# A change to a kernel

A Trainium2 kernel in raw Bass for eight cores. Each change is traced through the code before it is run; then its result is given, and at the end why.

## The inputs

From the reference program:

~~~python
kernel_name = 'mk_seq_postln_d1_jaxref_1024_0453b4'
def setup_inputs(seed: int = 0):
    np.random.seed(seed)
    _w = jnp.asarray
    def _L0_attn_setup():
        import jax, jax.numpy as jnp
        import numpy as np
        D_MODEL = 1024
        N_HEADS = 16
        D_LATENT = 256
        HEAD_DIM = D_MODEL // N_HEADS
        def apply_rope(x):
            B, T, H, D = x.shape
            inv_freq = 1.0 / 10000.0 ** (jnp.arange(0, D, 2, dtype=jnp.float32) / D)
            t = jnp.arange(T, dtype=jnp.float32)
            freqs = t[:, None] * inv_freq[None, :]
            sin_f = jnp.sin(freqs)[None, :, None, :]
            cos_f = jnp.cos(freqs)[None, :, None, :]
            x1, x2 = jnp.split(x, 2, axis=-1)
            return jnp.concatenate([x1 * cos_f - x2 * sin_f, x1 * sin_f + x2 * cos_f], axis=-1)
        key = jax.random.key(seed)
        ks = jax.random.split(key, 10)
        B, T = (4, 4096)
        s = lambda fan_in: 1.0 / np.sqrt(fan_in)
        return {'x': jax.random.normal(ks[0], (B, T, D_MODEL), dtype=jnp.float32), 'Wq': jax.random.normal(ks[1], (D_MODEL, D_MODEL), dtype=jnp.float32) * s(D_MODEL), 'bq': jnp.zeros((D_MODEL,), jnp.float32), 'Wdown': jax.random.normal(ks[2], (D_MODEL, D_LATENT), dtype=jnp.float32) * s(D_MODEL), 'bdown': jnp.zeros((D_LATENT,), jnp.float32), 'Wup': jax.random.normal(ks[3], (D_LATENT, 2 * D_MODEL), dtype=jnp.float32) * s(D_LATENT), 'bup': jnp.zeros((2 * D_MODEL,), jnp.float32), 'Wout': jax.random.normal(ks[4], (D_MODEL, D_MODEL), dtype=jnp.float32) * s(D_MODEL), 'bout': jnp.zeros((D_MODEL,), jnp.float32)}
    _L0_attn_in = _L0_attn_setup()
    def _L0_ffn_setup():
        import jax, jax.numpy as jnp
        import numpy as np
        DIM = 1024
        HIDDEN = 3072
        SCALE = 1.0 / 127.0
        def _dequant(w_int, dtype):
            return w_int.astype(dtype) * jnp.asarray(SCALE, dtype)
        key = jax.random.key(seed)
        k_x, k_g, k_u, k_d = jax.random.split(key, 4)
        x = jax.random.normal(k_x, (4, 2048, DIM), dtype=jnp.float32)
        w_gate = jax.random.randint(k_g, (HIDDEN, DIM), -127, 128, dtype=jnp.int32)
        w_up = jax.random.randint(k_u, (HIDDEN, DIM), -127, 128, dtype=jnp.int32)
        w_down = jax.random.randint(k_d, (DIM, HIDDEN), -127, 128, dtype=jnp.int32)
        return {'x': x, 'w_gate': w_gate, 'w_up': w_up, 'w_down': w_down}
    _L0_ffn_in = _L0_ffn_setup()
    _d = {
        "L0_attn_x": _L0_attn_in["x"],
        "L0_attn_Wq": _L0_attn_in["Wq"],
        "L0_attn_bq": _L0_attn_in["bq"],
        "L0_attn_Wdown": _L0_attn_in["Wdown"],
        "L0_attn_bdown": _L0_attn_in["bdown"],
        "L0_attn_Wup": _L0_attn_in["Wup"],
        "L0_attn_bup": _L0_attn_in["bup"],
        "L0_attn_Wout": _L0_attn_in["Wout"],
        "L0_attn_bout": _L0_attn_in["bout"],
        "L0_ffn_w_gate": _L0_ffn_in["w_gate"],
        "L0_ffn_w_up": _L0_ffn_in["w_up"],
        "L0_ffn_w_down": _L0_ffn_in["w_down"],
    }
    _x0 = _d["L0_attn_x"]
    _d["L0_attn_x"] = jax.random.normal(jax.random.fold_in(jax.random.key(seed), 1), (4, 8192, 1024), dtype=_x0.dtype)
    del _x0
    return _d
~~~

## The kernel

This version passes the check below. Parts that the changes do not touch are left out, as marked.

~~~python
import contextlib
import itertools
import numpy as np
import ml_dtypes
import concourse.bass as bass
import concourse.mybir as mybir
from concourse.bass_utils import run_bass_kernel_spmd
F32 = mybir.dt.float32
BF16 = mybir.dt.bfloat16
I32 = mybir.dt.int32
AF = mybir.ActivationFunctionType
ALU = mybir.AluOpType
AX = mybir.AxisListType
NCORES = 8
D = 1024
NH = 16
HD = 64
DL = 256
FF = 3072
TPC = 4096
ST = 512
NST = TPC // ST
NCH = TPC // 128
NB = 4
NM = FF // 128
EPS = 1e-5
SCL_FF = 1.0 / (127.0 * 127.0)
FIRST = ["L0", "L1"] + [f"K{j}" for j in range(8)] + [f"Q{j}" for j in range(8)]
VALUES = [f"V{m}{n}" for m in range(4) for n in range(2)]
PART = {
    (0, 0): ["L0", "L1", "V00"], (0, 1): ["Q0", "V01"],
# ... lines 32 to 35 left out
PART0 = {
    (0, 0): VALUES, (0, 1): [],
    (1, 0): ["L0", "L1"], (1, 1): ["V00", "V01", "V10", "V11", "Q0", "Q1"],
    (2, 0): ["V20", "V21", "V30", "V31", "Q2"], (2, 1): ["K0", "K1", "K2", "Q3"],
    (3, 0): ["Q4", "K3", "Q5"], (3, 1): ["K4", "K5", "Q6", "K6", "Q7", "K7"],
}
LEAD = 5
def on_act(s, u):
    return {"L": 1, "V": 0, "Q": 2, "K": 0 if s and u in ("K5", "K7") else 2}[u[0]]
def on_dve(s, u):
    return {"L": 0, "V": 1, "Q": 0, "K": 2 - on_act(s, u)}[u[0]]
def build_units():
    units = [(0, u) for u in FIRST]
    span = {}
    for s in range(1, NST):
        for c in range(4):
            for part in range(2):
                a = len(units)
                units += [(0 if s == 1 and c == 0 else s, u) for u in (PART0 if s == 1 else PART)[c, part]]
                span[s - 1, c, part] = (a, len(units))
    act = list(itertools.accumulate(on_act(s, u) for s, u in units))
    dve = list(itertools.accumulate(on_dve(s, u) for s, u in units))
    return units, span, act, dve
def build_nc():
    nc = bass.Bass("TRN2", target_bir_lowering=False)
    xt_d = nc.dram_tensor("xt", [NST, 128, 8 * ST], F32, kind="ExternalInput")
    xr_d = nc.dram_tensor("xr", [TPC, D], F32, kind="ExternalInput")
    wq_d = nc.dram_tensor("wq", [128, 8192], F32, kind="ExternalInput")
    wd_d = nc.dram_tensor("wd", [128, 2048], F32, kind="ExternalInput")
    wupk_d = nc.dram_tensor("wupk", [128, 2048], F32, kind="ExternalInput")
    wupv_d = nc.dram_tensor("wupv", [128, 2048], F32, kind="ExternalInput")
    wout_d = nc.dram_tensor("wout", [128, 8192], F32, kind="ExternalInput")
    wgu_d = nc.dram_tensor("wgu", [NM, 128, 2048], I32, kind="ExternalInput")
    wdn_d = nc.dram_tensor("wdn", [128, NM * 1024], I32, kind="ExternalInput")
    bias_d = nc.dram_tensor("bias", [128, 37], F32, kind="ExternalInput")
    bv_d = nc.dram_tensor("bv", [128, 1024], F32, kind="ExternalInput")
    bo_d = nc.dram_tensor("bo", [128, 1024], F32, kind="ExternalInput")
    odd_d = nc.dram_tensor("odd", [128, 16], I32, kind="ExternalInput")
    y_d = nc.dram_tensor("y", [TPC, D], F32, kind="ExternalOutput")
    v_s = [nc.dram_tensor(f"v_s{i}", [128, 4096], BF16) for i in range(2)]
    x1_s = nc.dram_tensor("x1_s", [TPC, D], BF16)
    wgu_s = nc.dram_tensor("wgu_s", [NM, 128, 2048], BF16)
    units, span, act_upto, dve_upto = build_units()
    NU = len(units)
    place = {(s, u): n for n, (s, u) in enumerate(units)}
    done = [max(place[s, u] for u in FIRST) for s in range(NST)]
# ... lines 82 to 84 left out
    late = contextlib.ExitStack()
    early = contextlib.ExitStack()
    stage = contextlib.ExitStack()
    with ctx:
        def sb(name, shape, dt, where=ctx):
            return where.enter_context(nc.sbuf_tensor(name, shape, dt))
        def sem(name):
            return ctx.enter_context(nc.semaphore(name))
        bias = sb("bias_sb", [128, 37], F32)
        bq, bk, bl, parity = bias[:, 0:16], bias[:, 16:32], bias[:, 32:34], bias[:, 34:36]
# ... lines 95 to 98 left out
        rstd = [sb(f"rstd{i}", [128, 1], F32) for i in range(2)]
        ve = [sb(f"ve{i}", [128, 1], F32) for i in range(2)]
        nmr = [sb(f"nmr{i}", [128, 1], F32) for i in range(2)]
        wgu = [sb(f"wgu{i}", [128, 2048], BF16) for i in range(4)]
        x1t0 = sb("x1t0", [128, 8 * 1024], BF16)
        sil = [sb(f"sil{i}", [128, 512], BF16) for i in range(4)]
        th = [sb(f"th{i}", [128, 512], F32) for i in range(2)]
        qh0 = sb("qh0", [128, 4096], BF16, late)
        kh0 = sb("kh0", [128, 4096], BF16, late)
        xt_f = sb("xt_f", [128, 4096], F32, stage)
        wd_f = sb("wd_f", [128, 2048], F32, stage)
        wupk_f = sb("wupk_f", [128, 2048], F32, stage)
        wq_f = sb("wq_f", [128, 8192], F32, stage)
        stage.close()
        wout = sb("wout_sb", [128, 8192], BF16, late)
        vg = [sb(f"vg{i}", [128, 4096], BF16, late) for i in range(2)]
        xb = [sb(f"xb{i}", [128, 1024], F32, late) for i in range(4)]
        qh = [qh0, sb("qh1", [128, 4096], BF16, late)]
        kh = [kh0, sb("kh1", [128, 4096], BF16, late)]
# ... lines 118 to 124 left out
        pt = [sb(f"pt{i}", [128, 512], BF16, late) for i in range(2)]
        zb = [sb(f"zb{i}", [128, 2048], BF16, late) for i in range(2)]
        ot = [sb(f"ot{i}", [128, 1024], BF16, late) for i in range(2)]
        x1b = [sb(f"x1b{i}", [128, 1024], BF16, late) for i in range(2)]
        bo = sb("bo_sb", [128, 1024], F32, late)
        wq = sb("wq_sb", [128, 8192], BF16, early)
        wd = sb("wd_sb", [128, 2048], BF16, early)
        wupk = sb("wupk_sb", [128, 2048], BF16, early)
        wupv = sb("wupv_sb", [128, 2048], BF16, early)
        bv = sb("bv_sb", [128, 1024], F32, early)
        xt = [sb(f"xt{i}", [128, 8 * ST], BF16, early) for i in range(2)]
        lat = sb("lat", [128, 2 * ST], BF16, early)
        vst = sb("vst", [128, 4096], BF16, early)
# ... lines 138 to 147 left out
        sp_ = ctx.enter_context(nc.psum_tensor("sp", [128, 2048], F32))
        pj = [ctx.enter_context(nc.psum_tensor(f"pj{i}", [128, 512], F32)) for i in range(4)]
        c_ld, bv_ld, bo_ld = sem("c_ld"), sem("bv_ld"), sem("bo_ld")
        xt0_ld = [sem(f"xt0_ld{c}") for c in range(8)]
        wd_ld, wk_ld = [sem(f"wd_ld{i}") for i in range(2)], [sem(f"wk_ld{i}") for i in range(2)]
        wq_ld = [sem(f"wq_ld{j}") for j in range(8)]
        wv_ld, wo_ld = sem("wv_ld"), sem("wo_ld")
        xt_ld = [sem(f"xt_ld{i}") for i in range(2)]
        xr_ld = [sem(f"xr_ld{i}") for i in range(4)]
        v_st, v_ld = sem("v_st"), [sem(f"v_ld{i}") for i in range(2)]
# ... lines 158 to 161 left out
        x1t_ld = [sem(f"x1t_ld{i}") for i in range(2)]
        x1r_ld = [sem(f"x1r_ld{i}") for i in range(3)]
        y_st = [sem(f"y_st{i}") for i in range(3)]
        dve_cast = sem("dve_cast")
        pe_ring, pe_s, pe_av, pe_o = sem("pe_ring"), sem("pe_s"), sem("pe_av"), sem("pe_o")
        act_ring, dve_ring = sem("act_ring"), sem("dve_ring")
        act_pk, dve_pk, dve_max, dve_sub = sem("act_pk"), sem("dve_pk"), sem("dve_max"), sem("dve_sub")
        act_exp, dve_sum, dve_rec, dve_wz = sem("act_exp"), sem("dve_sum"), sem("dve_rec"), sem("dve_wz")
        pool_pr, dve_pt, dve_z, act_ot = sem("pool_pr"), sem("dve_pt"), sem("dve_z"), sem("act_ot")
        pool_zero, pool_xb = sem("pool_zero"), sem("pool_xb")
# ... lines 172 to 174 left out
        dve_h, pe_dn, dve_r2, act_y = sem("dve_h"), sem("pe_dn"), sem("dve_r2"), sem("act_y")
        spg = sp_[:, :].rearrange("p (n c t) -> p n c t", n=16, t=2)
        def sync_prog(sp):
            sp.dma_start(wd_f[:, 0:1024], wd_d[:, 0:1024]).then_inc(wd_ld[0], 16)
            for c in range(8):
                sp.dma_start(xt_f[:, c * ST:(c + 1) * ST], xt_d[0, :, c * ST:(c + 1) * ST]).then_inc(xt0_ld[c], 16)
            sp.dma_start(wd_f[:, 1024:2048], wd_d[:, 1024:2048]).then_inc(wd_ld[1], 16)
            for i in range(2):
                sp.dma_start(wupk_f[:, 1024 * i:1024 * (i + 1)],
                             wupk_d[:, 1024 * i:1024 * (i + 1)]).then_inc(wk_ld[i], 16)
            for j in range(8):
                sp.dma_start(wq_f[:, j * 1024:(j + 1) * 1024], wq_d[:, j * 1024:(j + 1) * 1024]).then_inc(wq_ld[j], 16)
            def rows(j):
                sp.dma_start(xb[j % 4][:, :], xr_d[128 * j:128 * (j + 1), :]).then_inc(xr_ld[j % 4], 16)
            def values_out(s):
                sp.wait_ge(dve_ring, dve_upto[vdone[s]])
                sp.dma_start(v_s[s % 2][:, :], vst[:, :]).then_inc(v_st, 16)
            def values_in(s):
                sp.wait_ge(v_st, 16 * (s + 1))
                if s >= 2:
                    sp.wait_ge(pe_av, 8 * (s - 1))
                sp.dma_start(vg[s % 2][:, :].rearrange("p (i e) -> p i e", i=16),
                             bass.AP(v_s[s % 2], 0, [[256, 128], [32768, 16], [1, 256]])).then_inc(v_ld[s % 2], 16)
            def gate_up(n):
                sp.dma_start(wgu[n % 4][:, :], wgu_s[n % NM, :, :]).then_inc(wgu_ld[n % 4], 16)
            sp.wait_ge(dve_cast, 20)
            for j in range(4):
                rows(j)
            values_out(0)
            values_in(0)
            for k in range(NCH + 3):
                s, c = divmod(k, 4)
                if c == 3 and s + 1 < NST:
# ... lines 208 to 213 left out
                        x1_st[(k - 3) % 2], 16)
                    if k + 1 < NCH:
                        rows(k + 1)
                if k == 13:
                    sp.wait_ge(x1_st[0], 16 * 4)
                    sp.wait_ge(x1_st[1], 16 * 4)
                    x1_block(sp, 0)
# ... lines 221 to 251 left out
        def x1_block(sp, b):
            if b >= 2:
                sp.wait_ge(pe_gu, 4 * NM * (b - 1))
            for q in range(2):
                t0 = 1024 * b + 512 * q
                sp.dma_start_transpose(
                    x1t[b % 2][:, :].rearrange("p (c t) -> p c t", c=8)[:, :, 512 * q:512 * q + 512],
                    x1_s[t0:t0 + 512, :]).then_inc(x1t_ld[b % 2], 16)
        def y_store(sp, n):
            sp.wait_ge(act_y, n + 1)
            sp.dma_start(y_d[128 * n:128 * (n + 1), :], yb[n % 3][:, :]).then_inc(y_st[n % 3], 16)
        def gpsimd_prog(gp):
            gp.memset(zb[0][:, :], 0.0).then_inc(pool_zero, 1)
            gp.memset(zb[1][:, :], 0.0).then_inc(pool_zero, 1)
            gp.wait_ge(dve_cast, 17)
            gp.dma_start(wupv[:, :], wupv_d[:, :]).then_inc(wv_ld, 16)
            gp.dma_start(bv[:, :], bv_d[:, :]).then_inc(bv_ld, 16)
            gp.dma_start(xt[1][:, :], xt_d[1, :, :]).then_inc(xt_ld[1], 16)
            gp.dma_start(bo[:, :], bo_d[:, :]).then_inc(bo_ld, 16)
            gp.dma_start(wout[:, :], wout_d[:, :]).then_inc(wo_ld, 16)
            gp.wait_ge(c_ld, 32)
            def norm(j):
                gp.wait_ge(dve_mv, j + 1)
                if j >= 2:
                    if j - 2 < NCH:
                        gp.wait_ge(act_x1, j - 1)
                    else:
                        gp.wait_ge(act_y, j - 1 - NCH)
                gp.tensor_scalar_add(ve[j % 2][:, :], mv[j % 2][:, 1:2], EPS).then_inc(pool_ve, 1)
                gp.wait_ge(pool_ve, j + 1)
                gp.tensor_tensor(rstd[j % 2][:, :], ve[j % 2][:, :], mhalf, ALU.pow).then_inc(pool_rs, 1)
                gp.wait_ge(pool_rs, j + 1)
                gp.tensor_scalar(nmr[j % 2][:, :], mv[j % 2][:, 0:1], -1.0, rstd[j % 2][:, :],
                                 ALU.mult, ALU.mult).then_inc(pool_nm, 1)
            for k in range(NCH + 3):
                s, c = divmod(k, 4)
                if k < NCH and c == 0 and s + 2 < NST:
                    gp.wait_ge(pe_ring, xdone[s] + 1)
                    gp.dma_start(xt[s % 2][:, :], xt_d[s + 2, :, :]).then_inc(xt_ld[s % 2], 16)
                if 2 <= k < 2 + NM:
                    gp.dma_start(wgu_s[k - 2, :, :], wgu_d[k - 2, :, :]).then_inc(wgu_cv, 16)
                if k >= 3:
                    norm(k - 3)
                if k < NCH:
                    gp.wait_ge(dve_wz, k + 1)
                    if k >= 2:
                        gp.wait_ge(dve_pt, k - 1)
                    gp.tensor_mul(
                        pr[k % 2][:, :].rearrange("p (n t g) -> p n t g", n=16, t=2),
                        ex[k % 2][:, :].rearrange("p (n g) -> p n g", n=16).unsqueeze(2).broadcast_to([128, 16, 2, 16]),
                        wz[k % 2][:, :].rearrange("p (n t) -> p n t", n=16).unsqueeze(3).broadcast_to([128, 16, 2, 16]),
                    ).then_inc(pool_pr, 1)
                    if k == 0:
                        gp.wait_ge(bo_ld, 16)
                    gp.wait_ge(xr_ld[k % 4], 16 * (k // 4 + 1))
                    gp.tensor_add(xb[k % 4][:, :], xb[k % 4][:, :], bo[:, :]).then_inc(pool_xb, 1)
            gp.wait_ge(pe_o, 2 * NCH)
            gp.wait_ge(act_x1, NCH)
            gp.wait_ge(x1_st[0], 16 * (NCH // 2))
            gp.wait_ge(x1_st[1], 16 * (NCH // 2))
            for i in range(12):
                gp.wait_ge(pe_gu, 4 * (LEAD + i))
                gp.dma_start(wdn[:, 2048 * i:2048 * (i + 1)], wdn_d[:, 2048 * i:2048 * (i + 1)]).then_inc(wdn_ld, 16)
            for j in range(NCH, 2 * NCH):
                norm(j)
        banks = [[sp_[:, 512 * i:512 * (i + 1)] for i in range(4)], [p[:, :] for p in pj]]
        def tensor_prog(pe):
            def unit(n):
                s, u = units[n]
                out = pj[n % 4]
                if n >= 4:
                    pe.wait_ge(act_ring, act_upto[n - 4])
                    if dve_upto[n - 4]:
                        pe.wait_ge(dve_ring, dve_upto[n - 4])
                if u == "L0" and s:
                    pe.wait_ge(xt_ld[s % 2], 16 * ((s + 1) // 2 if s % 2 else s // 2))
                if u[0] == "L":
                    m = int(u[1])
                    if s == 0 and m == 1:
                        pe.wait_ge(dve_cast, 10)
                    for c in range(8):
                        if s == 0 and m == 0:
                            pe.wait_ge(dve_cast, c + 2)
                        mm = pe.matmul(out[:, :], wd[:, m * 1024 + c * 128:m * 1024 + (c + 1) * 128],
                                       xt[s % 2][:, c * ST:(c + 1) * ST], start=(c == 0), stop=(c == 7))
                elif u[0] == "V":
                    m, half = int(u[1]), int(u[2])
                    pe.wait_ge(act_ring, act_upto[place[s, "L1"]])
                    if s == 0:
                        pe.wait_ge(wv_ld, 16)
                    for c in range(2):
                        mm = pe.matmul(out[:, :], lat[:, c * ST + m * 128:c * ST + (m + 1) * 128],
                                       wupv[:, c * 1024 + half * 512:c * 1024 + (half + 1) * 512],
                                       start=(c == 0), stop=(c == 1))
                else:
                    j, nc_ = int(u[1]), 8 if u[0] == "Q" else 2
                    w, src = (wq, xt[s % 2]) if u[0] == "Q" else (wupk, lat)
                    if s == 0:
                        pe.wait_ge(dve_cast, 13 + j if u[0] == "Q" else 11 + j // 4)
                    if u[0] == "K":
                        pe.wait_ge(act_ring, act_upto[place[s, "L1"]])
                    for par in range(2):
                        for c in range(nc_):
                            x4 = src[:, c * ST:(c + 1) * ST].rearrange("p (k z r) -> p z k r", k=4, z=2)
                            a = (j * nc_ + c) * 128 + 64 * par
                            for z in range(2):
                                mm = pe.matmul(out[64 * z:64 * z + 64, 256 * par:256 * (par + 1)], w[:, a:a + 64],
                                               x4[:, z], start=(c == 0), stop=(c == nc_ - 1))
                mm.then_inc(pe_ring, 1)
            def gate_up(n, i, bank):
                up, t = divmod(i, 2)
                for c in range(8):
                    mm = pe.matmul(bank[i], wgu[n % 4][:, up * 1024 + c * 128:up * 1024 + (c + 1) * 128],
                                   x1t[n // NM % 2][:, c * 1024 + 512 * t:c * 1024 + 512 * (t + 1)],
                                   start=(c == 0), stop=(c == 7))
                mm.then_inc(pe_gu, 1)
            def lead(m, i):
                if m == 0 and i == 0:
                    pe.wait_ge(x1t_ld[0], 32)
                    pe.wait_ge(act_ring, act_upto[-1])
                    pe.wait_ge(dve_ring, dve_upto[-1])
                if i == 0:
                    pe.wait_ge(wgu_ld[m % 4], 16 * (m // 4 + 1))
                if m:
                    pe.wait_ge(dve_ga if i < 2 else dve_h, 2 * (m - 1) + i % 2 + 1)
                gate_up(m, i, banks[1])
            for n in range(len(FIRST)):
                unit(n)
            for k in range(NCH + 2):
                s, c = divmod(k, 4)
                if k < NCH:
                    pe.wait_ge(act_ring, act_upto[done[s]])
                    if dve_upto[done[s]]:
                        pe.wait_ge(dve_ring, dve_upto[done[s]])
                    if k >= 1:
                        pe.wait_ge(act_pk, 4 * k)
                        pe.wait_ge(dve_pk, 4 * k)
# ... lines 389 to 392 left out
                    for g in range(8):
                        for hf in range(2):
                            a = (8 * c + g) * 128
                            mm = pe.matmul(sp_[:, (8 * hf + g) * 128:(8 * hf + g + 1) * 128],
                                           qh[s % 2][64 * hf:64 * hf + 64, a:a + 128],
                                           kh[s % 2][64 * hf:64 * hf + 64, a:a + 128], start=True, stop=True)
                    mm.then_inc(pe_s, 1)
                if (s, c, 0) in span:
                    for n in range(*span[s, c, 0]):
# ... lines 402 to 405 left out
                if 1 <= k <= NCH:
# ... lines 407 to 411 left out
                    pe.wait_ge(v_ld[sj % 2], 16 * (sj // 2 + 1))
                    pe.wait_ge(dve_z, 4 * (j + 1))
                    if j >= 1:
                        pe.wait_ge(act_ot, 2 * j)
                    z4 = zb[j % 2][:, :].rearrange("p (n q e) -> p n q e", n=16, q=4)
                    for hf in range(2):
                        for g in range(8):
                            i8 = 8 * hf + g
                            for par in range(2):
                                mm = pe.matmul(
                                    sp_[64 * par:64 * par + 64, 1024 + 512 * hf + 64 * g:1024 + 512 * hf + 64 * (g + 1)],
                                    vg[sj % 2][:, i8 * 256 + cj * 64:i8 * 256 + cj * 64 + 64],
                                    z4[:, i8, :, 16 * par:16 * par + 16], start=True, stop=True)
                        mm.then_inc(pe_av, 1)
                if k >= 2:
                    j = k - 2
                    if j == 0:
                        pe.wait_ge(wo_ld, 16)
                    if k < NCH:
                        pe.wait_ge(act_pk, 4 * (k + 1))
                        pe.wait_ge(dve_pk, 4 * (k + 1))
# ... lines 433 to 478 left out
        def head_of(buf, par, j):
            return buf[:, :].rearrange("p (m e) -> p m e", e=32)[:, :, 16 * par + 2 * j:16 * par + 2 * j + 2]
        def head_in(bank, par):
            return bank[:, 256 * par:256 * (par + 1)].rearrange("p (m e) -> p m e", e=2)
        def scalar_prog(act):
# ... lines 484 to 487 left out
            def unit(n):
                s, u = units[n]
                if u[0] == "V":
                    return
                act.wait_ge(pe_ring, n + 1)
                if u[0] == "L":
                    m = int(u[1])
                    if s and m == 0:
                        act.wait_ge(pe_ring, max(done[s - 1], vdone[s - 1]) + 1)
                    act.activation(lat[:, m * ST:(m + 1) * ST], pj[n % 4][:, :], AF.Identity,
                                   bias=bl[:, m:m + 1]).then_inc(act_ring, 1)
                    return
                j = int(u[1])
                if j == 0 and s >= 2:
                    act.wait_ge(pe_s, 4 * (s - 1))
                buf, b_ = (kh, bk) if u[0] == "K" else (qh, bq)
                for par in range(on_act(s, u)):
                    act.activation(head_of(buf[s % 2], par, j), head_in(pj[n % 4], par), AF.Identity,
                                   bias=b_[:, 8 * par + j:8 * par + j + 1]).then_inc(act_ring, 1)
            def tanh(m, t):
                act.wait_ge(pe_gu, 4 * m + t + 1)
                if m:
                    act.wait_ge(dve_h, 2 * (m - 1) + t + 1)
                act.activation(th[t][:, :], banks[1][t], AF.Tanh, scale=0.5 / 127.0).then_inc(act_th, 1)
            for n in range(len(FIRST)):
                unit(n)
            for k in range(NCH + 3):
                s, c = divmod(k, 4)
                part = [n for n in range(*span[s, c, 0])] if (s, c, 0) in span else []
                if k < NCH:
                    act.wait_ge(pe_s, k + 1)
                    if k >= 2:
                        act.wait_ge(dve_sub, k - 1)
                    for q in range(4):
                        act.activation(s1[k % 2][32 * q:32 * q + 32, :].rearrange("p (n g) -> p n g", n=16),
                                       spg[32 * q:32 * q + 32, :, 16 * q:16 * q + 16, 0],
                                       AF.Copy).then_inc(act_pk, 1)
                    first = [n for n in part if units[n][1][0] != "V"][:1]
                    for n in first:
# ... lines 527 to 531 left out
                    for n in part:
                        if n not in first:
                            unit(n)
                if k - (NCH - 4) in range(LEAD):
                    for t in range(2):
                        tanh(k - (NCH - 4), t)
                if 1 <= k <= NCH:
# ... lines 539 to 541 left out
                    for hf in range(2):
                        act.wait_ge(pe_av, 2 * j + hf + 1)
                        act.activation(
                            ot[j % 2][:, :].rearrange("p (j z m e) -> p z m j e", j=8, z=2, e=2)[:, hf],
                            sp_[:, 1024 + 512 * hf:1024 + 512 * (hf + 1)].rearrange("p (m j e) -> p m j e", j=8, e=2),
                            AF.Copy).then_inc(act_ot, 1)
                if k >= 3:
                    j = k - 3
# ... lines 550 to 572 left out
                    act.activation(yb[n % 3][:, :], yb[n % 3][:, :], AF.Identity, bias=nmr[j % 2][:, :],
                                   scale=rstd[j % 2][:, :]).then_inc(act_y, 1)
        def vector_prog(v):
            pieces = ([(wd_ld[0], wd, wd_f, 0, 1024)]
                      + [(xt0_ld[c], xt[0], xt_f, c * ST, (c + 1) * ST) for c in range(8)]
                      + [(wd_ld[1], wd, wd_f, 1024, 2048)]
                      + [(wk_ld[i], wupk, wupk_f, 1024 * i, 1024 * (i + 1)) for i in range(2)]
                      + [(wq_ld[j], wq, wq_f, 1024 * j, 1024 * (j + 1)) for j in range(8)])
            for landed, dst, src, a, b in pieces:
                v.wait_ge(landed, 16)
                v.tensor_copy(dst[:, a:b], src[:, a:b]).then_inc(dve_cast, 1)
            v.wait_ge(c_ld, 32)
            v.wait_ge(bv_ld, 16)
            def unit(n):
                s, u = units[n]
                if not on_dve(s, u):
                    return
                if u[0] == "V":
                    m, half = int(u[1]), int(u[2])
                    if s and m == 0 and half == 0:
                        v.wait_ge(v_st, 16 * s)
                    v.wait_ge(pe_ring, n + 1)
                    v.tensor_add(
                        vst[:, :].rearrange("p (g m d) -> p g m d", g=16, m=4)[:, 8 * half:8 * half + 8, m, :],
                        pj[n % 4][:, :].rearrange("p (g d) -> p g d", g=8),
                        bv[:, 512 * half:512 * (half + 1)].rearrange("p (g d) -> p g d", g=8)).then_inc(dve_ring, 1)
                    return
                j = int(u[1])
                if s >= 2:
                    v.wait_ge(pe_s, 4 * (s - 1))
                v.wait_ge(pe_ring, n + 1)
                for par in range(2):
                    v.tensor_scalar(head_of(kh[s % 2], par, j), head_in(pj[n % 4], par),
                                    bk[:, 8 * par + j:8 * par + j + 1], None, ALU.add).then_inc(dve_ring, 1)
            def norm(j, src):
                for i in range(2):
                    v.wait_ge(dve_res if j < NCH else dve_r2, 2 * (j % NCH) + i + 1)
                    if j >= 2:
                        v.wait_ge(dve_mv, j - 1)
                    v.bn_stats(st6[j % 2][:, 6 * i:6 * i + 6], src[:, 512 * i:512 * (i + 1)]).then_inc(dve_bn, 1)
                v.wait_ge(dve_bn, 2 * j + 2)
                if j >= 2:
                    v.wait_ge(pool_nm, j - 1)
                v.bn_aggr(mv[j % 2][:, :], st6[j % 2][:, :]).then_inc(dve_mv, 1)
            def lead(m, t):
                v.wait_ge(act_th, 2 * m + t + 1)
                v.scalar_tensor_tensor(th[t][:, :], th[t][:, :], 1.0, banks[1][t], ALU.add, ALU.mult).then_inc(dve_ga, 1)
                v.wait_ge(dve_ga, 2 * m + t + 1)
                v.wait_ge(pe_gu, 4 * m + 2 + t + 1)
                if m == 0:
                    v.wait_ge(pe_s, NCH - 4)
                v.scalar_tensor_tensor(h[:, m * 1024 + 512 * t:m * 1024 + 512 * (t + 1)], th[t][:, :], 0.5 / 127.0,
                                       banks[1][2 + t], ALU.mult, ALU.mult).then_inc(dve_h, 1)
            v.wait_ge(pool_zero, 2)
            for k in range(NCH + 3):
                s, c = divmod(k, 4)
                i = k % 2
                if k < NCH:
# ... lines 631 to 638 left out
                    v.tensor_reduce(mx[i][:, :], s3, AX.X, ALU.max).then_inc(dve_max, 1)
                    v.wait_ge(dve_max, k + 1)
                    v.tensor_sub(s3, s3, mx[i][:, :].unsqueeze(2).broadcast_to([128, 16, 16])).then_inc(dve_sub, 1)
                    if (s, c, 0) in span:
                        for n in range(*span[s, c, 0]):
                            unit(n)
                if k >= 3:
                    norm(k - 3, xb[(k - 3) % 4])
                if k < NCH:
                    v.wait_ge(act_exp, k + 1)
                    v.tensor_reduce(sm[i][:, :], e3, AX.X, ALU.add).then_inc(dve_sum, 1)
                    v.wait_ge(dve_sum, k + 1)
                    v.reciprocal(rz[i][:, :], sm[i][:, :]).then_inc(dve_rec, 1)
# ... lines 652 to 654 left out
                    v.tensor_mul(wz[i][:, :].rearrange("p (n t) -> p n t", n=16),
                                 rz[i][:, :].unsqueeze(2).broadcast_to([128, 16, 2]),
                                 parity.unsqueeze(1).broadcast_to([128, 16, 2])).then_inc(dve_wz, 1)
                if k - (NCH - 4) in range(LEAD):
                    for t in range(2):
                        lead(k - (NCH - 4), t)
                if k < NCH:
                    v.wait_ge(pool_pr, k + 1)
                    if k >= 2:
                        v.wait_ge(dve_z, 4 * (k - 1))
                    v.transpose(pt[i][:, :], pr[i][:, :]).then_inc(dve_pt, 1)
                if 2 <= k < NCH + 2:
                    j = k - 2
                    v.wait_ge(pool_xb, j + 1)
                    for n in range(2):
                        v.wait_ge(pe_o, 2 * j + n + 1)
                        v.tensor_add(xb[j % 4][:, 512 * n:512 * (n + 1)], sp_[:, 512 * n:512 * (n + 1)],
                                     xb[j % 4][:, 512 * n:512 * (n + 1)]).then_inc(dve_res, 1)
                if k < NCH:
                    v.wait_ge(dve_pt, k + 1)
                    if k >= 2:
                        v.wait_ge(pe_av, 2 * (k - 1))
                    for q in range(4):
                        v.tensor_copy(
                            zb[i][32 * q:32 * q + 32, :].rearrange("p (n e) -> p n e", n=16)[:, :, 32 * q:32 * q + 32],
                            pt[i][32 * q:32 * q + 32, :].rearrange("p (n e) -> p n e", n=16)).then_inc(dve_z, 1)
                    if (s, c, 1) in span:
                        for n in range(*span[s, c, 1]):
                            unit(n)
# ... lines 684 to 717 left out
def _lhsT_pieces(W):
    K, M = W.shape
    kc, mt = K // 128, M // 128
    return np.ascontiguousarray(
        W.reshape(kc, 128, mt, 128).transpose(1, 2, 0, 3).reshape(128, mt * kc * 128))
def _rhs_pieces(W):
    K, N = W.shape
    return np.ascontiguousarray(W.reshape(K // 128, 128, N).transpose(1, 0, 2).reshape(128, K // 128 * N))
def kernel(L0_attn_x, L0_attn_Wq, L0_attn_bq, L0_attn_Wdown, L0_attn_bdown,
# ... lines 727 to 736 left out
    bo = np.asarray(L0_attn_bout, dtype=np.float32)
# ... lines 738 to 745 left out
    bk = np.ascontiguousarray(bu3[:, :HD]).reshape(D)
    bv = np.ascontiguousarray(bu3[order, HD:]).reshape(D)
    bias = np.zeros((128, 37), dtype=np.float32)
    for half in range(2):
# ... lines 750 to 760 left out
    common = dict(
        wq=_lhsT_pieces(Wq), wd=_lhsT_pieces(Wd), wupk=_lhsT_pieces(wk), wupv=_rhs_pieces(wv),
        wout=_rhs_pieces(Wo), wgu=wgu, wdn=_rhs_pieces(np.ascontiguousarray(wdn.T)),
        bias=bias, bv=np.ascontiguousarray(np.tile(bv[None, :], (128, 1))),
        bo=np.ascontiguousarray(np.tile(bo[None, :], (128, 1))), odd=odd,
# ... lines 766 to 781 left out
~~~

## The check

Each version is built for the chip and then run in the instruction-level simulator with its race detector on. The run must end, and the outputs must be finite and agree with the reference within bounds. A version can fail by a data race, a semaphore race, a deadlock, NaN or inf, wrong values, a read of memory that it has not written, or a refusal by the build. The simulator fills memory that was never written with NaN and refuses most reads of bytes that still belong to an earlier tile.

## Change 1, to the kernel above

~~~diff
--- before.py
+++ after.py
@@ -25,7 +25,7 @@
 NM = FF // 128
 EPS = 1e-5
 SCL_FF = 1.0 / (127.0 * 127.0)
-FIRST = ["L0", "L1"] + [f"K{j}" for j in range(8)] + [f"Q{j}" for j in range(8)]
+FIRST = [f"Q{j}" for j in range(8)] + ["L0", "L1"] + [f"K{j}" for j in range(8)]
 VALUES = [f"V{m}{n}" for m in range(4) for n in range(2)]
 PART = {
     (0, 0): ["L0", "L1", "V00"], (0, 1): ["Q0", "V01"],
@@ -40,10 +40,8 @@
     (3, 0): ["Q4", "K3", "Q5"], (3, 1): ["K4", "K5", "Q6", "K6", "Q7", "K7"],
 }
 LEAD = 5
-def on_act(s, u):
-    return {"L": 1, "V": 0, "Q": 2, "K": 0 if s and u in ("K5", "K7") else 2}[u[0]]
-def on_dve(s, u):
-    return {"L": 0, "V": 1, "Q": 0, "K": 2 - on_act(s, u)}[u[0]]
+def on_act(u):
+    return {"L": 1, "V": 0, "Q": 2, "K": 2}[u[0]]
 def build_units():
     units = [(0, u) for u in FIRST]
     span = {}
@@ -53,8 +51,8 @@
                 a = len(units)
                 units += [(0 if s == 1 and c == 0 else s, u) for u in (PART0 if s == 1 else PART)[c, part]]
                 span[s - 1, c, part] = (a, len(units))
-    act = list(itertools.accumulate(on_act(s, u) for s, u in units))
-    dve = list(itertools.accumulate(on_dve(s, u) for s, u in units))
+    act = list(itertools.accumulate(on_act(u) for _, u in units))
+    dve = list(itertools.accumulate(u[0] == "V" for _, u in units))
     return units, span, act, dve
 def build_nc():
     nc = bass.Bass("TRN2", target_bir_lowering=False)
@@ -85,6 +83,7 @@
     late = contextlib.ExitStack()
     early = contextlib.ExitStack()
     stage = contextlib.ExitStack()
+    stage0 = contextlib.ExitStack()
     with ctx:
         def sb(name, shape, dt, where=ctx):
             return where.enter_context(nc.sbuf_tensor(name, shape, dt))
@@ -99,6 +98,8 @@
         rstd = [sb(f"rstd{i}", [128, 1], F32) for i in range(2)]
         ve = [sb(f"ve{i}", [128, 1], F32) for i in range(2)]
         nmr = [sb(f"nmr{i}", [128, 1], F32) for i in range(2)]
+        wupv_f = sb("wupv_f", [128, 2048], F32, stage0)
+        stage0.close()
         wgu = [sb(f"wgu{i}", [128, 2048], BF16) for i in range(4)]
         x1t0 = sb("x1t0", [128, 8 * 1024], BF16)
         sil = [sb(f"sil{i}", [128, 512], BF16) for i in range(4)]
@@ -148,10 +149,12 @@
         sp_ = ctx.enter_context(nc.psum_tensor("sp", [128, 2048], F32))
         pj = [ctx.enter_context(nc.psum_tensor(f"pj{i}", [128, 512], F32)) for i in range(4)]
         c_ld, bv_ld, bo_ld = sem("c_ld"), sem("bv_ld"), sem("bo_ld")
-        xt0_ld = [sem(f"xt0_ld{c}") for c in range(8)]
+        xt0_ld = [sem(f"xt0_ld{c}") for c in range(4)]
+        xt1_ld = [sem(f"xt1_ld{i}") for i in range(2)]
         wd_ld, wk_ld = [sem(f"wd_ld{i}") for i in range(2)], [sem(f"wk_ld{i}") for i in range(2)]
         wq_ld = [sem(f"wq_ld{j}") for j in range(8)]
-        wv_ld, wo_ld = sem("wv_ld"), sem("wo_ld")
+        wv_ld = [sem(f"wv_ld{i}") for i in range(2)]
+        wo_ld = [sem(f"wo_ld{j}") for j in range(8)]
         xt_ld = [sem(f"xt_ld{i}") for i in range(2)]
         xr_ld = [sem(f"xr_ld{i}") for i in range(4)]
         v_st, v_ld = sem("v_st"), [sem(f"v_ld{i}") for i in range(2)]
@@ -162,7 +165,7 @@
         x1t_ld = [sem(f"x1t_ld{i}") for i in range(2)]
         x1r_ld = [sem(f"x1r_ld{i}") for i in range(3)]
         y_st = [sem(f"y_st{i}") for i in range(3)]
-        dve_cast = sem("dve_cast")
+        dve_cast, pool_cast, act_cast = sem("dve_cast"), sem("pool_cast"), sem("act_cast")
         pe_ring, pe_s, pe_av, pe_o = sem("pe_ring"), sem("pe_s"), sem("pe_av"), sem("pe_o")
         act_ring, dve_ring = sem("act_ring"), sem("dve_ring")
         act_pk, dve_pk, dve_max, dve_sub = sem("act_pk"), sem("dve_pk"), sem("dve_max"), sem("dve_sub")
@@ -175,15 +178,20 @@
         dve_h, pe_dn, dve_r2, act_y = sem("dve_h"), sem("pe_dn"), sem("dve_r2"), sem("act_y")
         spg = sp_[:, :].rearrange("p (n c t) -> p n c t", n=16, t=2)
         def sync_prog(sp):
-            sp.dma_start(wd_f[:, 0:1024], wd_d[:, 0:1024]).then_inc(wd_ld[0], 16)
-            for c in range(8):
-                sp.dma_start(xt_f[:, c * ST:(c + 1) * ST], xt_d[0, :, c * ST:(c + 1) * ST]).then_inc(xt0_ld[c], 16)
-            sp.dma_start(wd_f[:, 1024:2048], wd_d[:, 1024:2048]).then_inc(wd_ld[1], 16)
-            for i in range(2):
-                sp.dma_start(wupk_f[:, 1024 * i:1024 * (i + 1)],
-                             wupk_d[:, 1024 * i:1024 * (i + 1)]).then_inc(wk_ld[i], 16)
+            for c in range(4):
+                sp.dma_start(xt_f[:, c * 1024:(c + 1) * 1024], xt_d[0, :, c * 1024:(c + 1) * 1024]).then_inc(xt0_ld[c], 16)
             for j in range(8):
                 sp.dma_start(wq_f[:, j * 1024:(j + 1) * 1024], wq_d[:, j * 1024:(j + 1) * 1024]).then_inc(wq_ld[j], 16)
+            for landed, dst, src in ((wd_ld, wd_f, wd_d), (wk_ld, wupk_f, wupk_d), (wv_ld, wupv_f, wupv_d)):
+                for i in range(2):
+                    sp.dma_start(dst[:, 1024 * i:1024 * (i + 1)], src[:, 1024 * i:1024 * (i + 1)]).then_inc(landed[i], 16)
+            sp.dma_start(bv[:, :], bv_d[:, :]).then_inc(bv_ld, 16)
+            sp.wait_ge(dve_cast, 16)
+            for i, dst in enumerate((wd_f, wupk_f)):
+                sp.dma_start(dst[:, :], xt_d[1, :, 2048 * i:2048 * (i + 1)]).then_inc(xt1_ld[i], 16)
+            for j in range(8):
+                sp.dma_start(wq_f[:, j * 1024:(j + 1) * 1024], wout_d[:, j * 1024:(j + 1) * 1024]).then_inc(wo_ld[j], 16)
+            sp.dma_start(bo[:, :], bo_d[:, :]).then_inc(bo_ld, 16)
             def rows(j):
                 sp.dma_start(xb[j % 4][:, :], xr_d[128 * j:128 * (j + 1), :]).then_inc(xr_ld[j % 4], 16)
             def values_out(s):
@@ -197,11 +205,12 @@
                              bass.AP(v_s[s % 2], 0, [[256, 128], [32768, 16], [1, 256]])).then_inc(v_ld[s % 2], 16)
             def gate_up(n):
                 sp.dma_start(wgu[n % 4][:, :], wgu_s[n % NM, :, :]).then_inc(wgu_ld[n % 4], 16)
-            sp.wait_ge(dve_cast, 20)
+            values_out(0)
+            sp.wait_ge(pool_cast, 4)
+            values_in(0)
             for j in range(4):
+                sp.wait_ge(act_cast, j + 1)
                 rows(j)
-            values_out(0)
-            values_in(0)
             for k in range(NCH + 3):
                 s, c = divmod(k, 4)
                 if c == 3 and s + 1 < NST:
@@ -214,7 +223,7 @@
                         x1_st[(k - 3) % 2], 16)
                     if k + 1 < NCH:
                         rows(k + 1)
-                if k == 13:
+                if k == NCH - 8:
                     sp.wait_ge(x1_st[0], 16 * 4)
                     sp.wait_ge(x1_st[1], 16 * 4)
                     x1_block(sp, 0)
@@ -263,12 +272,11 @@
         def gpsimd_prog(gp):
             gp.memset(zb[0][:, :], 0.0).then_inc(pool_zero, 1)
             gp.memset(zb[1][:, :], 0.0).then_inc(pool_zero, 1)
-            gp.wait_ge(dve_cast, 17)
-            gp.dma_start(wupv[:, :], wupv_d[:, :]).then_inc(wv_ld, 16)
-            gp.dma_start(bv[:, :], bv_d[:, :]).then_inc(bv_ld, 16)
-            gp.dma_start(xt[1][:, :], xt_d[1, :, :]).then_inc(xt_ld[1], 16)
-            gp.dma_start(bo[:, :], bo_d[:, :]).then_inc(bo_ld, 16)
-            gp.dma_start(wout[:, :], wout_d[:, :]).then_inc(wo_ld, 16)
+            for i, src in enumerate((wd_f, wupk_f)):
+                gp.wait_ge(xt1_ld[i], 16)
+                for c in range(2):
+                    a = 2048 * i + 1024 * c
+                    gp.tensor_copy(xt[1][:, a:a + 1024], src[:, 1024 * c:1024 * (c + 1)]).then_inc(pool_cast, 1)
             gp.wait_ge(c_ld, 32)
             def norm(j):
                 gp.wait_ge(dve_mv, j + 1)
@@ -290,8 +298,6 @@
                     gp.dma_start(xt[s % 2][:, :], xt_d[s + 2, :, :]).then_inc(xt_ld[s % 2], 16)
                 if 2 <= k < 2 + NM:
                     gp.dma_start(wgu_s[k - 2, :, :], wgu_d[k - 2, :, :]).then_inc(wgu_cv, 16)
-                if k >= 3:
-                    norm(k - 3)
                 if k < NCH:
                     gp.wait_ge(dve_wz, k + 1)
                     if k >= 2:
@@ -301,10 +307,14 @@
                         ex[k % 2][:, :].rearrange("p (n g) -> p n g", n=16).unsqueeze(2).broadcast_to([128, 16, 2, 16]),
                         wz[k % 2][:, :].rearrange("p (n t) -> p n t", n=16).unsqueeze(3).broadcast_to([128, 16, 2, 16]),
                     ).then_inc(pool_pr, 1)
-                    if k == 0:
+                if k >= 3:
+                    norm(k - 3)
+                if 1 <= k <= NCH:
+                    j = k - 1
+                    if j == 0:
                         gp.wait_ge(bo_ld, 16)
-                    gp.wait_ge(xr_ld[k % 4], 16 * (k // 4 + 1))
-                    gp.tensor_add(xb[k % 4][:, :], xb[k % 4][:, :], bo[:, :]).then_inc(pool_xb, 1)
+                    gp.wait_ge(xr_ld[j % 4], 16 * (j // 4 + 1))
+                    gp.tensor_add(xb[j % 4][:, :], xb[j % 4][:, :], bo[:, :]).then_inc(pool_xb, 1)
             gp.wait_ge(pe_o, 2 * NCH)
             gp.wait_ge(act_x1, NCH)
             gp.wait_ge(x1_st[0], 16 * (NCH // 2))
@@ -323,22 +333,22 @@
                     pe.wait_ge(act_ring, act_upto[n - 4])
                     if dve_upto[n - 4]:
                         pe.wait_ge(dve_ring, dve_upto[n - 4])
-                if u == "L0" and s:
-                    pe.wait_ge(xt_ld[s % 2], 16 * ((s + 1) // 2 if s % 2 else s // 2))
+                if u == "L0" and s == 1:
+                    pe.wait_ge(pool_cast, 4)
+                elif u == "L0" and s:
+                    pe.wait_ge(xt_ld[s % 2], 16 * (s // 2))
                 if u[0] == "L":
                     m = int(u[1])
-                    if s == 0 and m == 1:
-                        pe.wait_ge(dve_cast, 10)
+                    if s == 0:
+                        pe.wait_ge(dve_cast, 13 + m)
                     for c in range(8):
-                        if s == 0 and m == 0:
-                            pe.wait_ge(dve_cast, c + 2)
                         mm = pe.matmul(out[:, :], wd[:, m * 1024 + c * 128:m * 1024 + (c + 1) * 128],
                                        xt[s % 2][:, c * ST:(c + 1) * ST], start=(c == 0), stop=(c == 7))
                 elif u[0] == "V":
                     m, half = int(u[1]), int(u[2])
                     pe.wait_ge(act_ring, act_upto[place[s, "L1"]])
                     if s == 0:
-                        pe.wait_ge(wv_ld, 16)
+                        pe.wait_ge(dve_cast, 18)
                     for c in range(2):
                         mm = pe.matmul(out[:, :], lat[:, c * ST + m * 128:c * ST + (m + 1) * 128],
                                        wupv[:, c * 1024 + half * 512:c * 1024 + (half + 1) * 512],
@@ -347,7 +357,7 @@
                     j, nc_ = int(u[1]), 8 if u[0] == "Q" else 2
                     w, src = (wq, xt[s % 2]) if u[0] == "Q" else (wupk, lat)
                     if s == 0:
-                        pe.wait_ge(dve_cast, 13 + j if u[0] == "Q" else 11 + j // 4)
+                        pe.wait_ge(dve_cast, 5 + j if u[0] == "Q" else 15 + j // 4)
                     if u[0] == "K":
                         pe.wait_ge(act_ring, act_upto[place[s, "L1"]])
                     for par in range(2):
@@ -381,8 +391,6 @@
                 s, c = divmod(k, 4)
                 if k < NCH:
                     pe.wait_ge(act_ring, act_upto[done[s]])
-                    if dve_upto[done[s]]:
-                        pe.wait_ge(dve_ring, dve_upto[done[s]])
                     if k >= 1:
                         pe.wait_ge(act_pk, 4 * k)
                         pe.wait_ge(dve_pk, 4 * k)
@@ -426,7 +434,7 @@
                 if k >= 2:
                     j = k - 2
                     if j == 0:
-                        pe.wait_ge(wo_ld, 16)
+                        pe.wait_ge(act_cast, 8)
                     if k < NCH:
                         pe.wait_ge(act_pk, 4 * (k + 1))
                         pe.wait_ge(dve_pk, 4 * (k + 1))
@@ -501,7 +509,9 @@
                 if j == 0 and s >= 2:
                     act.wait_ge(pe_s, 4 * (s - 1))
                 buf, b_ = (kh, bk) if u[0] == "K" else (qh, bq)
-                for par in range(on_act(s, u)):
+                if u == "Q0" and s == 1:
+                    act.wait_ge(act_cast, 8)
+                for par in range(2):
                     act.activation(head_of(buf[s % 2], par, j), head_in(pj[n % 4], par), AF.Identity,
                                    bias=b_[:, 8 * par + j:8 * par + j + 1]).then_inc(act_ring, 1)
             def tanh(m, t):
@@ -532,6 +542,11 @@
                     for n in part:
                         if n not in first:
                             unit(n)
+                    if k == 0:
+                        for j in range(8):
+                            act.wait_ge(wo_ld[j], 16)
+                            act.activation(wout[:, j * 1024:(j + 1) * 1024], wq_f[:, j * 1024:(j + 1) * 1024],
+                                           AF.Copy).then_inc(act_cast, 1)
                 if k - (NCH - 4) in range(LEAD):
                     for t in range(2):
                         tanh(k - (NCH - 4), t)
@@ -573,11 +588,11 @@
                     act.activation(yb[n % 3][:, :], yb[n % 3][:, :], AF.Identity, bias=nmr[j % 2][:, :],
                                    scale=rstd[j % 2][:, :]).then_inc(act_y, 1)
         def vector_prog(v):
-            pieces = ([(wd_ld[0], wd, wd_f, 0, 1024)]
-                      + [(xt0_ld[c], xt[0], xt_f, c * ST, (c + 1) * ST) for c in range(8)]
-                      + [(wd_ld[1], wd, wd_f, 1024, 2048)]
+            pieces = ([(xt0_ld[c], xt[0], xt_f, c * 1024, (c + 1) * 1024) for c in range(4)]
+                      + [(wq_ld[j], wq, wq_f, 1024 * j, 1024 * (j + 1)) for j in range(8)]
+                      + [(wd_ld[i], wd, wd_f, 1024 * i, 1024 * (i + 1)) for i in range(2)]
                       + [(wk_ld[i], wupk, wupk_f, 1024 * i, 1024 * (i + 1)) for i in range(2)]
-                      + [(wq_ld[j], wq, wq_f, 1024 * j, 1024 * (j + 1)) for j in range(8)])
+                      + [(wv_ld[i], wupv, wupv_f, 1024 * i, 1024 * (i + 1)) for i in range(2)])
             for landed, dst, src, a, b in pieces:
                 v.wait_ge(landed, 16)
                 v.tensor_copy(dst[:, a:b], src[:, a:b]).then_inc(dve_cast, 1)
@@ -585,25 +600,16 @@
             v.wait_ge(bv_ld, 16)
             def unit(n):
                 s, u = units[n]
-                if not on_dve(s, u):
+                if u[0] != "V":
                     return
-                if u[0] == "V":
-                    m, half = int(u[1]), int(u[2])
-                    if s and m == 0 and half == 0:
-                        v.wait_ge(v_st, 16 * s)
-                    v.wait_ge(pe_ring, n + 1)
-                    v.tensor_add(
-                        vst[:, :].rearrange("p (g m d) -> p g m d", g=16, m=4)[:, 8 * half:8 * half + 8, m, :],
-                        pj[n % 4][:, :].rearrange("p (g d) -> p g d", g=8),
-                        bv[:, 512 * half:512 * (half + 1)].rearrange("p (g d) -> p g d", g=8)).then_inc(dve_ring, 1)
-                    return
-                j = int(u[1])
-                if s >= 2:
-                    v.wait_ge(pe_s, 4 * (s - 1))
+                m, half = int(u[1]), int(u[2])
+                if s and m == 0 and half == 0:
+                    v.wait_ge(v_st, 16 * s)
                 v.wait_ge(pe_ring, n + 1)
-                for par in range(2):
-                    v.tensor_scalar(head_of(kh[s % 2], par, j), head_in(pj[n % 4], par),
-                                    bk[:, 8 * par + j:8 * par + j + 1], None, ALU.add).then_inc(dve_ring, 1)
+                v.tensor_add(
+                    vst[:, :].rearrange("p (g m d) -> p g m d", g=16, m=4)[:, 8 * half:8 * half + 8, m, :],
+                    pj[n % 4][:, :].rearrange("p (g d) -> p g d", g=8),
+                    bv[:, 512 * half:512 * (half + 1)].rearrange("p (g d) -> p g d", g=8)).then_inc(dve_ring, 1)
             def norm(j, src):
                 for i in range(2):
                     v.wait_ge(dve_res if j < NCH else dve_r2, 2 * (j % NCH) + i + 1)
@@ -639,9 +645,6 @@
                     v.tensor_reduce(mx[i][:, :], s3, AX.X, ALU.max).then_inc(dve_max, 1)
                     v.wait_ge(dve_max, k + 1)
                     v.tensor_sub(s3, s3, mx[i][:, :].unsqueeze(2).broadcast_to([128, 16, 16])).then_inc(dve_sub, 1)
-                    if (s, c, 0) in span:
-                        for n in range(*span[s, c, 0]):
-                            unit(n)
                 if k >= 3:
                     norm(k - 3, xb[(k - 3) % 4])
                 if k < NCH:
@@ -655,6 +658,9 @@
                     v.tensor_mul(wz[i][:, :].rearrange("p (n t) -> p n t", n=16),
                                  rz[i][:, :].unsqueeze(2).broadcast_to([128, 16, 2]),
                                  parity.unsqueeze(1).broadcast_to([128, 16, 2])).then_inc(dve_wz, 1)
+                    if (s, c, 0) in span:
+                        for n in range(*span[s, c, 0]):
+                            unit(n)
                 if k - (NCH - 4) in range(LEAD):
                     for t in range(2):
                         lead(k - (NCH - 4), t)
@@ -663,21 +669,22 @@
                     if k >= 2:
                         v.wait_ge(dve_z, 4 * (k - 1))
                     v.transpose(pt[i][:, :], pr[i][:, :]).then_inc(dve_pt, 1)
-                if 2 <= k < NCH + 2:
-                    j = k - 2
-                    v.wait_ge(pool_xb, j + 1)
-                    for n in range(2):
+                for n in range(2):
+                    if 2 <= k < NCH + 2:
+                        j = k - 2
+                        v.wait_ge(pool_xb, j + 1)
                         v.wait_ge(pe_o, 2 * j + n + 1)
                         v.tensor_add(xb[j % 4][:, 512 * n:512 * (n + 1)], sp_[:, 512 * n:512 * (n + 1)],
                                      xb[j % 4][:, 512 * n:512 * (n + 1)]).then_inc(dve_res, 1)
+                    if k < NCH:
+                        v.wait_ge(dve_pt, k + 1)
+                        if k >= 2:
+                            v.wait_ge(pe_av, 2 * (k - 1))
+                        for q in range(2 * n, 2 * n + 2):
+                            v.tensor_copy(
+                                zb[i][32 * q:32 * q + 32, :].rearrange("p (n e) -> p n e", n=16)[:, :, 32 * q:32 * q + 32],
+                                pt[i][32 * q:32 * q + 32, :].rearrange("p (n e) -> p n e", n=16)).then_inc(dve_z, 1)
                 if k < NCH:
-                    v.wait_ge(dve_pt, k + 1)
-                    if k >= 2:
-                        v.wait_ge(pe_av, 2 * (k - 1))
-                    for q in range(4):
-                        v.tensor_copy(
-                            zb[i][32 * q:32 * q + 32, :].rearrange("p (n e) -> p n e", n=16)[:, :, 32 * q:32 * q + 32],
-                            pt[i][32 * q:32 * q + 32, :].rearrange("p (n e) -> p n e", n=16)).then_inc(dve_z, 1)
                     if (s, c, 1) in span:
                         for n in range(*span[s, c, 1]):
                             unit(n)
~~~

### Trace

1. The hunks, in order.
 - `FIRST` puts Q0..Q7 ahead of L0, L1, K0..K7. `on_act` gives every K unit 2, and V units alone count for `dve_ring`.
 - `wupv_f` (8 KiB per partition) is opened and freed under `stage0`, just ahead of `wgu`.
 - Semaphores: `xt0_ld` has 4 entries; `xt1_ld`, `wv_ld[2]`, `wo_ld[8]`, `pool_cast`, `act_cast` are new.
 - sync: new load order; `xt_d[1]` goes into `wd_f`/`wupk_f` and `wout_d` into `wq_f`; `rows` waits on `act_cast`; `x1_block` 0 moves to k == 24.
 - gpsimd: casts `xt[1]`; `norm` follows the product; the `xb` addition lags one trip.
 - tensor: new `dve_cast`, `pool_cast`, `act_cast` thresholds.
 - scalar: casts `wout` at k = 0; s = 1's Q0 waits for `act_cast` 8.
 - vector: new cast list; part-0 units move from after `dve_sub` to after `dve_wz`; residual additions and `zb` copies interleave.

2. Cast counts. The vector list is 4 xt pieces (1..4), 8 wq pieces (5..12), 2 wd (13, 14), 2 wupk (15, 16), 2 wupv (17, 18). Q waits `5 + j`, which covers all xt pieces and wq piece j. L waits `13 + m`; K waits `15 + j // 4`; V waits 18. Q0 gives 5, Q7 gives 12, K7 gives 16. Each threshold names its piece, so this closes.

3. Staging overlap. Relative to the start of `xt_f`, in KiB: `xt_f` 0-16, `wd_f` 16-24, `wupk_f` 24-32, `wq_f` 32-64. The later tensors give `wout` 0-16, `vg` 16-32, `xb` 32-48, `qh1` 48-56, `kh1` 56-64. Can a reload land on unread weights? `sp.wait_ge(dve_cast, 16)` covers every cast out of those four buffers. `values_in(0)` writes `vg[0]` after `pool_cast` 4. `rows(j)` writes the bytes of `wq_f` piece j after `act_cast` j + 1. Unit Q0 of s = 1 waits for `act_cast` 8 before `qh1`, and K0 of s = 1 comes later on the same engine. All close.

4. `wupv_f` covers `wgu[0]` and `wgu[1]`. The sync queue writes `wgu` only by `gate_up`, whose call sites are left out. If those calls sit in the k loop, they follow `values_out(0)`, which waits for V results, and those need `dve_cast` 18. No printed line places a call earlier.

5. `xt_ld`. Chunk 1 no longer increments `xt_ld[1]`, so chunk 3 brings it to 16, and the wait is `16 * (3 // 2)` = 16. Chunk 2 gives 16 on `xt_ld[0]`, and chunk 5 gives 32 on `xt_ld[1]`. These agree. The reload of `xt[0]` waits for `xdone[0] + 1`. The definition of `xdone` is left out; with L now behind Q in `FIRST`, whether it covers L1 cannot be read.

6. `x1_block` at k = 24 waits for 64 on each `x1_st`, when more stores have been issued than at k = 13. The lines that reuse `x1b` are left out, so nothing is concluded here.

7. Moved vector units, first trips. The vector order in a trip is now `dve_sub`, `norm`, `v.wait_ge(act_exp, k + 1)`, sum, reciprocal, `dve_wz`, then part-0 units. The scalar order is the `s1` copies, `first`, hidden lines 527 to 531, then the rest of the part. `first` is the first unit of the part that is not V. The exponential must run in every trip below NCH, also when `first` is empty, so it cannot sit inside `for n in first:`. The remaining printed lines of that block hold no exponential, and the rest of `part` follows in line 532. The five hidden lines therefore hold the loop body and then the exponential that increments `act_exp`.
 At k = 0, part (0, 0) is `VALUES`, units 18 to 25, and `first` is empty. The exponential does not wait for them, the vector engine reaches them after `dve_wz`, and the ring drains. This trip closes.
 At k = 1, part (1, 0) is L0, L1 (units 26, 27, since part (0, 1) is empty). L0 is in `first`. The tensor engine needs unit 22 drained, a V unit of k = 0, already done. This trip closes. Part (1, 1) is V00, V01, V10, V11, Q0, Q1, units 28 to 33, handled at the end of the vector trip.

8. k = 2. Part (2, 0) is `["V20", "V21", "V30", "V31", "Q2"]`, units 34 to 38. Does the scalar engine's early Q2 depend on a vector unit of the same part?
 - Scalar: `first` is [38]. `unit(38)` executes `act.wait_ge(pe_ring, 39)` before the exponential of k = 2.
 - Tensor: unit 38 uses `pj[38 % 4]` = `pj[2]`, the bank of unit 34. It executes `pe.wait_ge(dve_ring, dve_upto[34])`. V counts up to 34 are 8 (units 18..25), 4 (units 28..31) and 1 for V20, so the threshold is 13.
 - Vector: increment 13 of `dve_ring` is V20's `tensor_add`, in `span[0, 2, 0]`, now after `dve_wz` of k = 2. Ahead of it stands `v.wait_ge(act_exp, 3)`.
 - `act_exp` 3 is the exponential of k = 2, which stands behind `unit(38)` on the scalar queue.

 The circle is complete: scalar waits for matmul 38, the tensor engine for V20's drain, the vector engine for the exponential. The Trainium skill's PSUM page states that ScalarE and VectorE queues are strict FIFO, and its TensorE page that matmuls stay in program order, so no engine can step round its wait.

9. Could another source satisfy one link? `dve_ring` is incremented only by V units after the change, in unit order, and 12 is the most before V20. `pe_ring` is incremented once per unit in order, so 39 needs unit 38. No second increment of `act_exp` is printed, and an exponential for trip 2 cannot come from an earlier trip. In the code before the change the V units stood before `wait_ge(act_exp, k + 1)`, and the exponential needs only `dve_sub`, so the circle was open there. The move is what closes it.

10. Remaining places. In the interleaved block, `dve_z` still rises by 4 per trip, and each `zb` copy still follows `dve_pt` and `pe_av`. The `pool_xb` wait of j + 1 at k = j + 2 is met by the gpsimd addition at trip j + 1. The gpsimd product ahead of `norm` removes a wait from its path. These close.

11. Weighing. The circle in step 8 is met at k = 2 on every schedule, since it depends only on program order and counts. The one earlier doubt is the unseen `xdone` of step 5, which could give a race at k = 0 but has no printed line against it. The forecast is that the run stops in a deadlock in the third attention trip.

Verdict before the run: it deadlocks (chance of passing: 4 in 100).

### Result

The version deadlocked.

~~~text
DeadlockException: Deadlock detected!
simulate(): machine quiescent with 5 timeline(s) still parked — deadlock:
  Core 0: DVE waits for ACT, ACT waits for PE, PE waits for DVE.
  Core 0: DVE is stuck at I-13963 (EventSemaphore, just before kernel.py:652): act_exp (Sem169) is 2 and must be >= 3. ACT I-12319 (Activation, kernel.py:541) would add 1, but comes 5 instructions after I-12314, where ACT is stuck; 29 more instructions would add to it.
  Core 0: ACT is stuck at I-12314 (EventSemaphore, just before kernel.py:515): pe_ring (Sem159) is 38 and must be >= 39. PE I-1903 (Matmult, kernel.py:368) would add 1, but comes 32 instructions after I-1871, where PE is stuck; 169 more instructions would add to it.
  Core 0: PE is stuck at I-1871 (EventSemaphore, just before kernel.py:368): dve_ring (Sem164) is 12 and must be >= 13. DVE I-13971 (TensorTensor, kernel.py:609) would add 1, but comes 8 instructions after I-13963, where DVE is stuck; 51 more instructions would add to it.
  Core 0: PL is stuck at I-568 (EventSemaphore, just before kernel.py:305): dve_wz (Sem172) is 2 and must be >= 3. DVE I-13969 (TensorTensor, kernel.py:658) would add 1, but comes 6 instructions after I-13963, where DVE is stuck; 29 more instructions would add to it.
  Core 0: SP is stuck at I-90 (EventSemaphore, just before kernel.py:199): dve_ring (Sem164) is 12 and must be >= 16. DVE I-13971 (TensorTensor, kernel.py:609) would add 1, but comes 8 instructions after I-13963, where DVE is stuck; 51 more instructions would add to it.
~~~

## Trying a fix

Step 8 found this circle. DVE's `act_exp` 2 of 3, ACT's `pe_ring` 38 of 39 and PE's `dve_ring` 12 of 13 are its links. `first` picks unit 38 from behind V20; it must take only a part's leading unit, which keeps the vector move intact.

~~~diff
--- before.py
+++ after.py
@@ -533,5 +533,5 @@
                                        spg[32 * q:32 * q + 32, :, 16 * q:16 * q + 16, 0],
                                        AF.Copy).then_inc(act_pk, 1)
-                    first = [n for n in part if units[n][1][0] != "V"][:1]
+                    first = [n for n in part[:1] if units[n][1][0] != "V"]
                     for n in first:
                         unit(n)
~~~

A leading unit's bank depends only on earlier parts, so no exponential waits for a V unit of its own trip. Q2 still runs once, in the loop over the rest of `part`, and every ring count keeps its order. The left-out `PART` rows come under the same rule. The main risk is the left-out `xdone`, which may not cover L1 now that L follows Q, and other waits past trip 2 that the deadlock hid. Chance of passing: 77 in 100.

The patched version passed the check.

The pass confirms that ACT's early unit closed the circle, and it bears out the unread `xdone` for this check only; the patched version was not run on a chip. It cures the fault and adds no wait. It gives up Q2's early drain at k = 2, and likewise in any left-out `PART` list that opens with a V unit and holds a non-V unit later. "it must take only a part's leading unit" is too strong: moving the part-0 V units back before the `act_exp` wait, where they stood before the change, would by the code also open this circle, at the price of the vector move (not run).

## Why change 1 failed

The rule: an engine may run a unit ahead of a result only if that unit's ring slot (n - 4) is freed without that result. It comes from the code's waits, with the skill's in-order ScalarE and VectorE queues and program-order matmuls. Before the change, V20 ran on DVE ahead of the `act_exp` wait. The skill names unsatisfiable semaphore waits as a cause of hangs, so a chip would hang too (not run).

The trace in hindsight. Step 8 decided it. Step 9's "the exponential needs only `dve_sub`" is false: before the change too, ACT put it behind Q2, as neither `first` nor the lines from there to the exponential are in the diff. Step 7 inferred the exponential's place from left-out lines; the message confirms it, with ACT stuck five instructions before that activation. Steps 4, 5 and 6 left `gate_up` calls, `xdone` and `x1b` reuse open. The patched version passes with those lines unchanged, so the check found no fault there; for a chip that settles nothing.

To carry over. When a drain is moved behind another engine's result, check whether that engine first waits for a later unit whose ring slot (n - 4) needs the moved drain. Do this with real unit numbers for each part list, as the order inside one list decided this case.
